# Reordering the Vector-engine schedule of the Householder tridiagonalisation step, with scalar entries and sign taken one step ahead

A Trainium2 kernel in raw Bass, reviewed for correctness before it was run.

## The reference

~~~python
import numpy as np
import jax
import jax.numpy as jnp
def _softmax(x, axis=-1):
    return jax.nn.softmax(x, axis=axis)
def _gelu(x):
    return jax.nn.gelu(x, approximate=True)
def _silu(x):
    return jax.nn.silu(x)
def _sigmoid(x):
    return jax.nn.sigmoid(x)
def _layernorm(x, axis=-1, eps=1e-05):
    m = jnp.mean(x, axis=axis, keepdims=True)
    v = jnp.var(x, axis=axis, keepdims=True)
    return (x - m) / jnp.sqrt(v + eps)
def _scatter_add(tgt, idx, src, axis=0):
    return tgt.at[idx].add(src)
def _segment_sum(src, seg, n):
    return jax.ops.segment_sum(src, seg, n)
kernel_name = 'mk_adj_preln_d2_adj_r2_d65c6b'
def setup_inputs(seed: int=0):
    np.random.seed(seed)
    _w = jnp.asarray
    def _rec_inputs():
        import jax
        import jax.numpy as jnp
        _gk = jax.random.key(seed)
        x = -7.135e-05 + 1 * jax.random.normal(jax.random.fold_in(_gk, 1), (128, 120, 512), jnp.float32)
        _a = jax.random.bernoulli(jax.random.fold_in(_gk, 2), 0.0666667, (120, 120))
        _a = jnp.logical_or(_a, jnp.swapaxes(_a, -1, -2))
        _af = _a.astype(jnp.float32)
        _d = jnp.maximum(_af.sum(-1), 1.0) ** (-0.5)
        _af = _af * _d[..., :, None] * _d[..., None, :]
        adj = _af
        return (x, adj)
    x, adj = _rec_inputs()
    def _L0_gnn_setup():
        import jax, jax.numpy as jnp
        import numpy as np
        B, N, D_IN, HID, D_OUT = (64, 120, 512, 128, 512)
        BN_EPS = 1e-05
        def _pw_conv(x, w, b):
            return jnp.einsum('bcl,oc->bol', x, w) + b[None, :, None]
        def _maxpool2(x):
            Bx, C, L = x.shape
            return x.reshape(Bx, C, L // 2, 2).max(axis=-1)
        key = jax.random.key(seed)
        ks = jax.random.split(key, 12)
        feats = jax.random.normal(ks[0], (B, N, D_IN), jnp.float32)
        R = jax.random.uniform(ks[1], (N, N), jnp.float32)
        A = 0.5 * (R + R.T) * (1.0 - jnp.eye(N, dtype=jnp.float32))
        s = lambda fan: 1.0 / np.sqrt(fan)
        return {'features': feats, 'A': A, 'W1': jax.random.normal(ks[2], (D_IN, HID), jnp.float32) * s(D_IN), 'b1': jnp.zeros((HID,), jnp.float32), 'W2': jax.random.normal(ks[3], (HID, D_OUT), jnp.float32) * s(HID), 'b2': jnp.zeros((D_OUT,), jnp.float32), 'g_w': jax.random.normal(ks[4], (HID, N), jnp.float32) * s(N), 'g_b': jnp.zeros((HID,), jnp.float32), 'th_w': jax.random.normal(ks[5], (HID, N), jnp.float32) * s(N), 'th_b': jnp.zeros((HID,), jnp.float32), 'ph_w': jax.random.normal(ks[6], (HID, N), jnp.float32) * s(N), 'ph_b': jnp.zeros((HID,), jnp.float32), 'wo_w': jax.random.normal(ks[7], (N, HID), jnp.float32) * s(HID), 'wo_b': jnp.zeros((N,), jnp.float32), 'bn_gamma': jax.random.normal(ks[8], (N,), jnp.float32), 'bn_beta': jnp.zeros((N,), jnp.float32), 'bn_mean': jnp.zeros((N,), jnp.float32), 'bn_var': jnp.ones((N,), jnp.float32)}
    _L0_gnn_all = _L0_gnn_setup()
    _L0_gnn_in = {k: v for k, v in _L0_gnn_all.items() if k in ('W1', 'b1', 'W2', 'b2', 'g_w', 'g_b', 'th_w', 'th_b', 'ph_w', 'ph_b', 'wo_w', 'wo_b', 'bn_gamma', 'bn_beta', 'bn_mean', 'bn_var')}
    del _L0_gnn_all
    def _L1_gnn_setup():
        import jax, jax.numpy as jnp
        import numpy as np
        DIM = 199
        K_HOP = 3
        def _khop_support(n, k):
            A = np.eye(n, dtype=np.float64)
            idx = np.arange(n)
            A[idx, (idx + 1) % n] = 1.0
            A[(idx + 1) % n, idx] = 1.0
            S = np.linalg.matrix_power(A, k)
            return (S > 0).astype(np.float32)
        key = jax.random.key(seed)
        kx, kk = jax.random.split(key)
        batch, n, f = (128, DIM, 512)
        x = jax.random.normal(kx, (batch, n, f), dtype=jnp.float32)
        support = jnp.asarray(_khop_support(n, K_HOP))
        limit = float(np.sqrt(6.0 / (n + n)))
        kernel = jax.random.uniform(kk, (n, n), minval=-limit, maxval=limit, dtype=jnp.float32)
        bias = jnp.zeros((f,), dtype=jnp.float32)
        return {'x': x, 'support': support, 'kernel': kernel, 'bias': bias}
    _L1_gnn_all = _L1_gnn_setup()
    _L1_gnn_in = {k: v for k, v in _L1_gnn_all.items() if k in ('bias',)}
    del _L1_gnn_all
    return {'x': x, 'adj': adj, 'L0_gnn_W1': _L0_gnn_in['W1'], 'L0_gnn_b1': _L0_gnn_in['b1'], 'L0_gnn_W2': _L0_gnn_in['W2'], 'L0_gnn_b2': _L0_gnn_in['b2'], 'L0_gnn_g_w': _L0_gnn_in['g_w'], 'L0_gnn_g_b': _L0_gnn_in['g_b'], 'L0_gnn_th_w': _L0_gnn_in['th_w'], 'L0_gnn_th_b': _L0_gnn_in['th_b'], 'L0_gnn_ph_w': _L0_gnn_in['ph_w'], 'L0_gnn_ph_b': _L0_gnn_in['ph_b'], 'L0_gnn_wo_w': _L0_gnn_in['wo_w'], 'L0_gnn_wo_b': _L0_gnn_in['wo_b'], 'L0_gnn_bn_gamma': _L0_gnn_in['bn_gamma'], 'L0_gnn_bn_beta': _L0_gnn_in['bn_beta'], 'L0_gnn_bn_mean': _L0_gnn_in['bn_mean'], 'L0_gnn_bn_var': _L0_gnn_in['bn_var'], 'L1_gnn_bias': _L1_gnn_in['bias']}
def reference(x, adj, L0_gnn_W1, L0_gnn_b1, L0_gnn_W2, L0_gnn_b2, L0_gnn_g_w, L0_gnn_g_b, L0_gnn_th_w, L0_gnn_th_b, L0_gnn_ph_w, L0_gnn_ph_b, L0_gnn_wo_w, L0_gnn_wo_b, L0_gnn_bn_gamma, L0_gnn_bn_beta, L0_gnn_bn_mean, L0_gnn_bn_var, L1_gnn_bias):
    import jax
    import jax.numpy as jnp
    def _L0_gnn_ref(features, A, W1, b1, W2, b2, g_w, g_b, th_w, th_b, ph_w, ph_b, wo_w, wo_b, bn_gamma, bn_beta, bn_mean, bn_var):
        import jax, jax.numpy as jnp
        import numpy as np
        B, N, D_IN, HID, D_OUT = (64, 120, 512, 128, 512)
        BN_EPS = 1e-05
        def _pw_conv(x, w, b):
            return jnp.einsum('bcl,oc->bol', x, w) + b[None, :, None]
        def _maxpool2(x):
            Bx, C, L = x.shape
            return x.reshape(Bx, C, L // 2, 2).max(axis=-1)
        degv = A.sum(axis=0) + A.sum(axis=1) - jnp.diagonal(A)
        dinv = jax.lax.stop_gradient(degv ** (-0.5))
        Lap = jnp.diag(degv) - A
        Ln = dinv[:, None] * Lap * dinv[None, :]
        _, U = jnp.linalg.eigh(Ln)
        agg = jnp.einsum('vn,bvd->bnd', U, features)
        h = jax.nn.relu(agg @ W1 + b1)
        out = h @ W2 + b2
        x = out
        g_x = _maxpool2(_pw_conv(x, g_w, g_b)).transpose(0, 2, 1)
        theta_x = _pw_conv(x, th_w, th_b).transpose(0, 2, 1)
        phi_x = _maxpool2(_pw_conv(x, ph_w, ph_b))
        f = jnp.einsum('blc,bcm->blm', theta_x, phi_x)
        f_div_C = jax.nn.softmax(f, axis=-1)
        y = jnp.einsum('blm,bmc->blc', f_div_C, g_x).transpose(0, 2, 1)
        w_y = _pw_conv(y, wo_w, wo_b)
        inv_std = (bn_var + BN_EPS) ** (-0.5)
        w_y = (w_y - bn_mean[None, :, None]) * (inv_std * bn_gamma)[None, :, None] + bn_beta[None, :, None]
        z = w_y + x
        return jnp.einsum('nv,bvd->bnd', U, z) + z
    def _L1_gnn_ref(x, support, kernel, bias):
        import jax, jax.numpy as jnp
        import numpy as np
        DIM = 199
        K_HOP = 3
        def _khop_support(n, k):
            A = np.eye(n, dtype=np.float64)
            idx = np.arange(n)
            A[idx, (idx + 1) % n] = 1.0
            A[(idx + 1) % n, idx] = 1.0
            S = np.linalg.matrix_power(A, k)
            return (S > 0).astype(np.float32)
        W = support * kernel
        out = jnp.einsum('bnf,nm->bmf', x, W)
        out = out + bias
        return out
    h = jnp.maximum(_layernorm(x, axis=-1), 0.0)
    x = x + _L0_gnn_ref(h, adj, L0_gnn_W1, L0_gnn_b1, L0_gnn_W2, L0_gnn_b2, L0_gnn_g_w, L0_gnn_g_b, L0_gnn_th_w, L0_gnn_th_b, L0_gnn_ph_w, L0_gnn_ph_b, L0_gnn_wo_w, L0_gnn_wo_b, L0_gnn_bn_gamma, L0_gnn_bn_beta, L0_gnn_bn_mean, L0_gnn_bn_var)
    h = jnp.maximum(_layernorm(x, axis=-1), 0.0)
    x = x + _L1_gnn_ref(h, adj, adj, L1_gnn_bias)
    return x
_drawn_inputs = setup_inputs
def setup_inputs(seed=0):
    import zlib
    import numpy as np
    out = dict(_drawn_inputs(seed))
    spreads = {'L0_gnn_b1': (0.0, 0.1),
     'L0_gnn_b2': (0.0, 0.1),
     'L0_gnn_g_b': (0.0, 0.1),
     'L0_gnn_th_b': (0.0, 0.1),
     'L0_gnn_ph_b': (0.0, 0.1),
     'L0_gnn_wo_b': (0.0, 0.1),
     'L0_gnn_bn_beta': (0.0, 0.1),
     'L0_gnn_bn_mean': (0.0, 0.1),
     'L0_gnn_bn_var': (1.0, 0.2),
     'L1_gnn_bias': (0.0, 0.1)}
    factors = {}
    for name, (base, spread) in spreads.items():
        noise = np.random.default_rng([zlib.crc32(name.encode()), seed]).standard_normal(out[name].shape)
        drawn = base * np.exp(spread * noise) if base else spread * noise
        out[name] = jnp.asarray(drawn.astype(out[name].dtype))
    for name, factor in factors.items():
        out[name] = (out[name] * factor).astype(out[name].dtype)
    return out
~~~

## The kernel before

This version passed the check below.

Parts that the change does not touch are left out, as marked.

~~~python
import concourse.bass as bass
from concourse import mybir
from contextlib import ExitStack
def spectral_attention_mix(
    nc, x, adj, W1, b1, W2, b2, g_w, g_b, th_w, th_b, ph_w, ph_b,
    wo_w, wo_b, bn_gamma, bn_beta, bn_mean, bn_var, l1_bias, out,
):
    F32 = mybir.dt.float32
    ALU = mybir.AluOpType
    ACT = mybir.ActivationFunctionType
    AX = mybir.AxisListType
    B, N, D = x.shape
    H = W1.shape[1]
    C = g_w.shape[0]
    M = D // 2
    KC = D // 128
    MC = M // 128
    NA = N + 1
    EPS = 1e-5
    STEPS = N - 2
    HALF = N // 2
    F = 8
    PASSES = 5
    LO, HI = -0.0113, 2.0127
    GRID = (HI - LO) / (N * F)
    LEAF = N // 8
    TOL = 8 * 2.0 ** -24 * 1.27
    SCALE = 2.0 ** 30
    ROUNDS = 7
    PER = (N - 1) // ROUNDS
    ctx = ExitStack()
    with ctx:
        def sb(name, shape):
            return ctx.enter_context(nc.sbuf_tensor(name, shape, F32))
        def sem(name):
            return ctx.enter_context(nc.semaphore(name))
        bank = [ctx.enter_context(nc.psum_tensor(f"bank{i}", [128, 512], F32)) for i in range(8)]
        ones = sb("ones", [128, 128])
        ident = sb("ident", [128, 128])
        ident15 = sb("ident15", [128, 128])
        after = sb("after", [128, 2 * N + 1])
# ... lines 42 to 61 left out
        U = sb("U", [N, N])
        UTI = sb("UTI", [NA, N])
        VT = sb("VT", [C, N])
# ... lines 65 to 95 left out
        A = sb("A", [N, N])
        onehot = sb("onehot", [N, 2, N])
        masks = sb("masks", [N, 2, 2, N])
        ar = sb("ar", [N, 2, N])
        lap = sb("lap", [N, N])
        rn = sb("rn", [N, N])
        ub = sb("ub", [N, N])
        c10 = sb("c10", [N, 2])
        junk4 = sb("junk4", [N, N])
        junk2 = sb("junk2", [N, N])
        junk3 = sb("junk3", [N, N])
        tb = sb("tb", [N, N])
        junk = sb("junk", [N, N])
        A1 = sb("A1", [N, N])
        sc = sb("sc", [N, 40])
        acol = sb("acol", [N, 1])
        ucol = sb("ucol", [N, 2])
        Db = sb("Db", [N, N])
        Eb = sb("Eb", [N, N])
        ne2 = sb("ne2", [N, N])
        ne2r = sb("ne2r", [N, N])
        DD = sb("DD", [N, N, 2])
# ... lines 118 to 133 left out
        S = sb("S", [N, N])
        QT = sb("QT", [N, N])
# ... lines 136 to 138 left out
        IB = sb("IB", [N, NA])
# ... lines 140 to 145 left out
        pow_in = sem("pow_in")
        hot_ready = sem("hot_ready")
        a_ready = sem("a_ready")
        norm2_ready = sem("norm2_ready")
        norm_ready = sem("norm_ready")
        p_ready = sem("p_ready")
        u_ready = sem("u_ready")
        qu_done = sem("qu_done")
        Q_ready = sem("Q_ready")
        row0_done = sem("row0_done")
        t_done = sem("t_done")
        sum_ready = sem("sum_ready")
        mean_ready = sem("mean_ready")
        ssq_ready = sem("ssq_ready")
        r1_done = sem("r1_done")
        masks_ready = sem("masks_ready")
        P_kept = sem("P_kept")
        xl_loaded = [sem(f"xl_loaded{i}") for i in range(2)]
        x_loaded = [sem(f"x_loaded{i}") for i in range(4)]
        h_ready = sem("h_ready")
        hT_done = sem("hT_done")
        hT_ready = sem("hT_ready")
        P_done = sem("P_done")
        P_ready = sem("P_ready")
        h1_done = sem("h1_done")
        h1_ready = sem("h1_ready")
        x2_done = sem("x2_done")
        x2_ready = sem("x2_ready")
        phi_done = sem("phi_done")
        phi_pooled = sem("phi_pooled")
        g_done = sem("g_done")
        g_pooled = sem("g_pooled")
        q_done = sem("q_done")
        q_ready = sem("q_ready")
        vg_done = sem("vg_done")
        vg_ready = sem("vg_ready")
        f_done = sem("f_done")
        nmax_ready = sem("nmax_ready")
        exp_done = sem("exp_done")
        inv_ready = sem("inv_ready")
        p_ready2 = sem("p_ready2")
        pT_done = sem("pT_done")
        pT_ready = sem("pT_ready")
        r_done = sem("r_done")
        xp_ready = sem("xp_ready")
        st1_done = sem("st1_done")
        mv1_ready = sem("mv1_ready")
        nm1_ready = sem("nm1_ready")
        st2_done = sem("st2_done")
        mv2_ready = sem("mv2_ready")
        nm2_ready = sem("nm2_ready")
        hp_ready = sem("hp_ready")
        mix_done = sem("mix_done")
        out_added = sem("out_added")
        out_saved = [sem(f"out_saved{i}") for i in range(2)]
        mx_ready = sem("mx_ready")
        pool_ln = sem("pool_ln")
        U4 = 4
        FIRST, LAST = 4, B + 3
        TURNS = (B - 1 - FIRST) // U4
        AFTER = FIRST + U4 * TURNS
        class Batch:
            def __init__(self, j, n):
                self.j, self.n = j, n
            def exists(self):
                return self.j is not None or 0 <= self.n < B
            def plus(self, k):
                return Batch(self.j, self.n + k)
            def count(self, times=1, more=0):
                whole = times * (self.n + 1) + more
                return whole if self.j is None else self.j * (U4 * times) + whole
            def turn(self, slots, by=16):
                whole = by * (self.n // slots + 1)
                return whole if self.j is None else self.j * (U4 // slots * by) + whole
            def of(self, a):
                return a[self.n] if self.j is None else a[bass.ds(self.j * U4 + self.n, 1)].rearrange("a n d -> (a n) d")
        def arrived(t, s):
            return (t - s) * 8 + 16
        def wait(eng, event, value):
            if not isinstance(value, int) or value > 0:
                eng.wait_ge(event, value)
        def steps(eng, body, first=0):
            for s in range(first, FIRST):
                body(Batch(None, s))
            with eng.Fori(0, TURNS) as j:
                for u in range(U4):
                    body(Batch(j, FIRST + u))
            for s in range(AFTER, LAST):
                body(Batch(None, s))
        block = ctx.enter_context(nc.Block())
        CONSTS = 17
        LOADS = 19
        HH = 18
        mark = {}
        @block.vector
        def _(dve):
            at = {"base": 0, "n": 0, "i": None, "per": 0}
            def here():
                if at["i"] is None:
                    return at["base"] + at["n"]
                return at["i"] * at["per"] + (at["base"] + at["n"])
            def step(ins):
                at["n"] += 1
                ins.then_inc(v, 1)
            def link(ins):
                step(ins)
                dve.wait_ge(v, here())
            def settle():
                dve.wait_ge(v, here())
            def looped(count, per, body):
                start = at["base"] + at["n"]
                with dve.Fori(0, count) as i:
                    at.update(base=start, n=0, i=i, per=per)
                    body(i)
                    assert at["n"] == per, (at["n"], per)
                at.update(base=start + count * per, n=0, i=None, per=0)
            def ttr(out_, a, b, acc, first=0.0):
                return dve.tensor_tensor_reduce(out=out_, in0=a, in1=b, scale=1.0, scalar=first,
                                                op0=ALU.mult, op1=ALU.add, accum_out=acc)
            def stt(out_, a, s_, b, op0, op1):
                return dve.scalar_tensor_tensor(out=out_, in0=a, scalar=s_, in1=b, op0=op0, op1=op1)
            def c1(k, w=1):
                return sc[:, k:k + w]
            I_N = ident[0:N, 0:N]
            AT = bank[0][0:N, 0:N]
            dve.wait_ge(const, CONSTS)
            dve.wait_ge(loaded, 16 * LOADS)
            dve.tensor_copy(QT[:, :], I_N)
            dve.memset(ra[:, :], 0.0)
            dve.memset(rb[:, :], 0.0)
            step(dve.tensor_tensor(mixW[0:N, :], adj_s[:, :], adj_s[:, :], op=ALU.mult))
            dve.tensor_scalar(c1(13), nodes[:, 4:5], EPS, None, ALU.add).then_inc(pow_in, 1)
            step(dve.tensor_reduce(c1(4), adj_s[:, :], AX.X, ALU.add))
            dve.wait_ge(pe, 3)
            step(dve.tensor_reduce(c1(5), AT, AX.X, ALU.add))
            step(ttr(junk[:, :], adj_s[:, :], I_N, c1(6)))
            dve.tensor_copy(gwT[:, :], bank[4][0:NA, 0:C])
            step(dve.tensor_copy(phT[:, :], bank[5][0:NA, 0:C]))
            link(dve.tensor_tensor(tb[:, :], adj_s[:, :], AT, op=ALU.add))
            link(dve.tensor_scalar(tb[:, :], tb[:, :], 0.5, None, ALU.mult))
            link(dve.tensor_tensor(c1(7), c1(4), c1(5), op=ALU.add))
            dve.tensor_tensor(c1(8), c1(7), c1(6), op=ALU.subtract).then_inc(pow_in, 1)
            dve.wait_ge(pow_in, 2)
            link(stt(lap[:, :], I_N, c1(8), tb[:, :], ALU.mult, ALU.subtract))
            dve.wait_ge(powed, 2)
            link(dve.tensor_scalar(junk[:, :], I_N, c1(9), None, ALU.mult))
            mark['diag'] = here()
            link(dve.tensor_tensor(c1(15), nodes[:, 1:2], c1(14), op=ALU.mult))
            step(dve.tensor_scalar(wos[:, :], wo_s[:, :], c1(15), None, ALU.mult))
            link(dve.tensor_tensor(c1(16), nodes[:, 0:1], nodes[:, 3:4], op=ALU.subtract))
            step(stt(IB[:, N:NA], c1(16), c1(15), nodes[:, 2:3], ALU.mult, ALU.add))
            step(dve.tensor_copy(IB[:, 0:N], I_N))
            dve.wait_ge(pe, 4)
            settle()
            stt(A[:, :], lap[:, :], c1(9), bank[1][0:N, 0:N], ALU.mult, ALU.mult).then_inc(a_ready, 1)
            dve.wait_ge(a_ready, 1)
            def take_row(k, s, src):
                dve.wait_ge(masks_ready, k + 1)
                link(dve.tensor_tensor(ar[:, s, :], src, masks[:, s, 0, :], op=ALU.mult))
                ttr(junk[:, :], ar[:, s, :], ar[:, s, :], c1(s), 1e-30).then_inc(norm2_ready, 1)
            def take_column(s):
                step(ttr(junk2[:, :], ar[:, s, :], I_N, acol[:, :]))
            def update_Q(k, s, first=False):
                if not first:
                    dve.wait_ge(Q_ready, k)
                dve.wait_ge(qu_done, k + 1)
                stt(QT[:, :], bank[1][0:N, 0:N], c10[:, s:s + 1], QT[:, :], ALU.mult, ALU.add).then_inc(Q_ready, 1)
            def reflect(k, s, first):
                Au, a, u, r1 = bank[3][0:N, 0:N], ar[:, s, :], ub[:, :], bank[2][0:N, 0:N]
                alpha = ar[:, s, bass.ds(k + 1, 1)]
                settle()
                step(dve.tensor_scalar(c1(2), alpha, 0.0, 2.0, ALU.is_ge, ALU.mult))
                signs = here()
                if not first:
                    update_Q(k - 1, 1 - s, isinstance(k, int))
                dve.wait_ge(v, signs)
                dve.wait_ge(norm_ready, k + 1)
                link(stt(c1(3), c1(2), -1.0, c1(5), ALU.add, ALU.mult))
                dve.wait_ge(hot_ready, k + 2)
                stt(ucol[:, s:s + 1], onehot[:, 1 - s, 0:1], c1(3), acol[:, :], ALU.mult, ALU.add).then_inc(u_ready, 1)
                step(stt(c1(4), alpha, c1(3), c1(s), ALU.mult, ALU.add))
                c_there = here()
                step(stt(u, masks[:, s, 1, :], c1(3), a, ALU.mult, ALU.add))
                dve.wait_ge(v, c_there)
                step(dve.reciprocal(c1(7), c1(4)))
                settle()
                step(dve.tensor_scalar(c1(9), ub[:, bass.ds(k + 1, 1)], c1(7), None, ALU.mult))
                dve.wait_ge(u_ready, k + 1)
                step(dve.tensor_scalar(c10[:, s:s + 1], ucol[:, s:s + 1], c1(7), -1.0, ALU.mult, ALU.mult))
                dve.wait_ge(p_ready, k + 1)
                link(ttr(junk3[:, :], Au, u, c1(6)))
                link(dve.tensor_scalar(c1(8), c1(6), c1(7), 0.5, ALU.mult, ALU.mult))
                link(stt(tb[:, :], u, c1(8), Au, ALU.mult, ALU.subtract))
                step(dve.tensor_scalar(c1(10), tb[:, bass.ds(k + 1, 1)], c1(7), None, ALU.mult))
                dve.wait_ge(r1_done, k + 1)
                link(stt(rn[:, :], tb[:, :], c1(9), r1, ALU.mult, ALU.add))
                link(stt(rn[:, :], u, c1(10), rn[:, :], ALU.mult, ALU.add))
                take_row(k + 1, 1 - s, rn[:, :])
                step(ttr(junk4[:, :], tb[:, :], I_N, c1(11)))
                column = here()
                take_column(1 - s)
                step(stt(A1[:, :], tb[:, :], c10[:, s:s + 1], A[:, :], ALU.mult, ALU.subtract))
                dve.wait_ge(v, column)
                link(dve.tensor_scalar(c1(12), c1(11), c1(7), None, ALU.mult))
                stt(A[:, :], u, c1(12), A1[:, :], ALU.mult, ALU.subtract).then_inc(a_ready, 1)
            dve.wait_ge(row0_done, 1)
            take_row(0, 0, bank[0][0:N, 0:N])
            take_column(0)
            reflect(0, 0, True)
            reflect(1, 1, False)
            start = at["base"] + at["n"]
            with dve.Fori(2, STEPS - 1, 2) as i:
                for s in range(2):
                    at.update(base=start + (s - 2) * HH, n=0, i=i, per=HH)
                    reflect(i + s, s, False)
                    assert at["n"] == HH, at["n"]
            at.update(base=start + (STEPS - 2) * HH, n=0, i=None, per=0)
            settle()
            update_Q(STEPS - 1, 1)
            dve.wait_ge(a_ready, STEPS + 1)
            step(dve.tensor_tensor(tb[:, :], A[:, :], I_N, op=ALU.mult))
            step(dve.tensor_tensor(rn[:, :], A[:, :], ident[0:N, 1:N + 1], op=ALU.mult))
            mark['tridiagonal'] = here()
            dve.wait_ge(t_done, 1)
            step(dve.tensor_copy(Db[:, :], bank[6][0:N, 0:N]))
            link(dve.tensor_copy(Eb[:, :], bank[7][0:N, 0:N]))
            step(dve.tensor_copy(DD[:, :, 0], Db[:, :]))
            step(dve.tensor_copy(DD[:, :, 1], Db[:, ::-1]))
            link(dve.tensor_tensor(ne2[:, :], Eb[:, :], Eb[:, :], op=ALU.mult))
            link(dve.tensor_scalar(ne2[:, :], ne2[:, :], 1e-20, -1.0, ALU.max, ALU.mult))
            link(dve.tensor_copy(ne2r[:, 0:N - 1], ne2[:, 0:N - 1][:, ::-1]))
            STEP, LOW = c1(22), c1(23)
            def sturm_counts():
                step(dve.tensor_tensor(
                    Dl[:, :, :, :].rearrange("p i s f -> p (i s) f"),
                    DD[:, 0:HALF, :].rearrange("p i s -> p (i s)").unsqueeze(2).broadcast_to([N, N, F]),
                    lam[:, :].unsqueeze(1).broadcast_to([N, N, F]), op=ALU.subtract))
                settle()
                link(dve.tensor_copy(Qt[:, 0, :, :], Dl[:, 0, :, :]))
                for i in range(1, HALF):
                    link(dve.reciprocal(rq[:, :, :], Qt[:, i - 1, :, :]))
                    step(stt(Qt[:, i, 0, :], rq[:, 0, :], ne2[:, i - 1:i], Dl[:, i, 0, :], ALU.mult, ALU.add))
                    link(stt(Qt[:, i, 1, :], rq[:, 1, :], ne2[:, N - 1 - i:N - i], Dl[:, i, 1, :], ALU.mult, ALU.add))
                link(dve.reciprocal(rq[:, 0, :], Qt[:, HALF - 1, 0, :]))
                link(stt(Qt[:, HALF - 1, 1, :], rq[:, 0, :], ne2[:, HALF - 1:HALF], Qt[:, HALF - 1, 1, :], ALU.mult, ALU.add))
                link(dve.tensor_scalar(Qt[:, :, :, :], Qt[:, :, :, :], 0.0, None, ALU.is_lt))
                link(dve.tensor_reduce(cnt[:, :], Qt[:, :, :, :].rearrange("p i s f -> p f (i s)"), AX.X, ALU.add))
            link(dve.tensor_scalar(lam[:, :], grid[0:N, :], GRID, LO, ALU.mult, ALU.add))
            sturm_counts()
            link(dve.tensor_tensor(spread[:, :, :], ident[0:N, 0:N].unsqueeze(1).broadcast_to([N, F, N]),
                                   cnt[:, :].unsqueeze(2).broadcast_to([N, F, N]), op=ALU.mult))
            mark['spread'] = here()
            for s in range(2):
                dve.wait_ge(pe, 5 + s)
                step(dve.tensor_scalar(spread[:, s * F // 2:(s + 1) * F // 2, :],
                                       bank[6 + s][0:N, 0:F * N // 2].rearrange("p (f n) -> p f n", f=F // 2),
                                       jcol[0:N, :], 0.0, ALU.is_le, ALU.add, accum_out=c1(24 + s)))
            settle()
            link(dve.tensor_tensor(c1(26), c1(24), c1(25), op=ALU.add))
            step(dve.tensor_scalar(LOW, c1(26), GRID, LO, ALU.mult, ALU.add))
            link(dve.memset(STEP, GRID / F))
            def refine(p):
                settle()
                link(dve.tensor_scalar(lam[:, :], fvec[0:N, :], STEP, LOW, ALU.mult, ALU.add))
                sturm_counts()
                link(dve.tensor_scalar(cnt[:, :], cnt[:, :], jcol[0:N, :], 0.0, ALU.is_le, ALU.add, accum_out=c1(24)))
                link(stt(LOW, c1(24), STEP, LOW, ALU.mult, ALU.add))
                step(dve.tensor_scalar(STEP, STEP, 1.0 / F, None, ALU.mult))
            looped(PASSES, 3 * HALF + 7, refine)
            settle()
            link(stt(c1(27), STEP, F / 2.0, LOW, ALU.mult, ALU.add))
            step(dve.tensor_scalar(dlv[:, :, :], DD[:, :, :], c1(27), SCALE, ALU.subtract, ALU.mult))
            step(dve.tensor_scalar(Eb[:, :], Eb[:, :], SCALE, None, ALU.mult))
            step(dve.tensor_scalar(ne2[:, :], ne2[:, :], SCALE * SCALE, None, ALU.mult))
            link(dve.tensor_scalar(ne2r[:, 0:N - 1], ne2r[:, 0:N - 1], SCALE * SCALE, None, ALU.mult))
            step(stt(piv[:, 0, :], dlv[:, 0, :], 0.0, dlv[:, 0, :], ALU.is_equal, ALU.add))
            step(stt(pq[:, 1, :], dlv[:, 0, :], 0.0, dlv[:, 0, :], ALU.is_equal, ALU.add))
            def pivots(r):
                settle()
                for k in range(PER):
                    i = r * PER + k
                    link(dve.reciprocal(rq[:, :, 0], pq[:, 1, :]))
                    step(stt(pq[:, 0, 0:1], rq[:, 0, 0:1], ne2[:, bass.ds(i, 1)],
                             dlv[:, bass.ds(i + 1, 1), 0], ALU.mult, ALU.add))
                    link(stt(pq[:, 0, 1:2], rq[:, 1, 0:1], ne2r[:, bass.ds(i, 1)],
                             dlv[:, bass.ds(i + 1, 1), 1], ALU.mult, ALU.add))
                    link(stt(pq[:, 1, :], pq[:, 0, :], 0.0, pq[:, 0, :], ALU.is_equal, ALU.add))
                    step(dve.tensor_copy(piv[:, bass.ds(i + 1, 1), :].rearrange("p a s -> p (a s)"), pq[:, 1, :]))
            looped(ROUNDS, 5 * PER, pivots)
            settle()
            up, down = piv[:, :, 0], piv[:, ::-1, 1]
            link(dve.tensor_tensor(zu[:, :], up, down, op=ALU.add))
            link(dve.tensor_tensor(zu[:, :], zu[:, :], dlv[:, :, 0], op=ALU.subtract))
# ... lines 439 to 442 left out
            link(stt(hot[:, :], z[:, :], 1.0, zu[:, :], ALU.is_equal, ALU.mult))
            step(dve.reciprocal(ra[:, 0:N - 1], up[:, 0:N - 1]))
            link(dve.reciprocal(rb[:, 1:N], down[:, 1:N]))
            step(stt(ra[:, 0:N - 1], ra[:, 0:N - 1], -1.0, Eb[:, 0:N - 1], ALU.mult, ALU.mult))
            link(stt(rb[:, 1:N], rb[:, 1:N], -1.0, Eb[:, 0:N - 1], ALU.mult, ALU.mult))
# ... lines 448 to 452 left out
            link(dve.tensor_tensor(z[:, :], z[:, :], hot[:, :], op=ALU.subtract))
            ttr(junk[:, :], z[:, :], z[:, :], c1(18)).then_inc(pow_in, 1)
            dve.wait_ge(powed, 3)
            link(dve.tensor_scalar(z[:, :], z[:, :], c1(19), None, ALU.mult))
# ... lines 457 to 461 left out
            lo_, hi_ = slice(LEAF - 1, 7 * LEAF, LEAF), slice(LEAF, 7 * LEAF + 1, LEAF)
            link(dve.tensor_scalar(t7(1), Eb[:, lo_], 0.0, 2.0, ALU.is_ge, ALU.mult))
            link(dve.tensor_scalar(t7(1), t7(1), 1.0, None, ALU.subtract))
            step(dve.tensor_tensor(t7(2), t7(1), Eb[:, lo_], op=ALU.mult))
# ... lines 466 to 468 left out
            link(dve.tensor_tensor(t7(5), piv[:, lo_, 1][:, ::-1], t7(2), op=ALU.subtract))
            step(dve.reciprocal(t7(4), t7(4)))
            link(dve.reciprocal(t7(5), t7(5)))
            link(dve.tensor_tensor(t7(4), t7(4), t7(5), op=ALU.add))
            link(dve.tensor_tensor(t7(4), t7(4), t7(2), op=ALU.mult))
# ... lines 474 to 481 left out
            step(dve.tensor_scalar(t7(7), t7(7), 1.0, None, ALU.subtract))
            link(dve.tensor_scalar(c1(31), z[:, 0:1], 0.0, 2.0, ALU.is_ge, ALU.mult))
            link(dve.tensor_scalar(c1(31), c1(31), 1.0, None, ALU.subtract))
            def choose(out_, flag, a, b):
# ... lines 486 to 494 left out
            for k, q in ((2, 0), (6, 2)):
                link(dve.tensor_tensor(c1(33), quarters[:, q:q + 1], quarters[:, q + 1:q + 2], op=ALU.is_ge))
                choose(c1(34), c1(33), cut(10, k - 1), cut(10, k + 1))
                choose(cut(10, k), cut(6, k), cut(7, k), c1(34))
            link(dve.tensor_tensor(c1(33), k7[:, 9, 0:1], k7[:, 9, 1:2], op=ALU.is_ge))
            choose(c1(34), c1(33), cut(10, 2), cut(10, 6))
            choose(c1(35), cut(6, 4), cut(7, 4), c1(34))
            link(dve.tensor_scalar(z[:, :], z[:, :], c1(35), None, ALU.mult))
            mark['z'] = here()
            dve.wait_ge(pe, 7)
            step(dve.tensor_copy(S[:, :], bank[0][0:N, 0:N]))
            mark['s'] = here()
            dve.wait_ge(pe, 8)
            step(dve.tensor_copy(U0[:, :], bank[2][0:N, 0:N]))
            step(dve.tensor_copy(UT0[:, :], bank[3][0:N, 0:N]))
            mark['u0'] = here()
            dve.wait_ge(pe, 9)
            step(stt(NSw[:, :], bank[0][0:N, 0:N], -0.5, ident15[0:N, 0:N], ALU.mult, ALU.add))
            mark['ns'] = here()
            dve.wait_ge(pe, 10)
            step(dve.tensor_copy(U[:, :], bank[1][0:N, 0:N]))
            step(dve.tensor_tensor(UTI[0:N, :], I_N, bank[2][0:N, 0:N], op=ALU.add))
            mark['u'] = here()
            dve.wait_ge(pe, 11)
            settle()
            step(dve.tensor_copy(VT[:, :], bank[0][0:C, 0:N]))
            step(dve.tensor_copy(UTI[:, :], bank[3][0:NA, 0:N]))
            mark['weights'] = here()
            settle()
            def norm_stats(b, src, st, mv, st_done, mv_ready):
                dve.bn_stats(st[:, b.n % 2, :], src).then_inc(st_done, 1)
# ... lines 526 to 541 left out
            def vector_step(a):
# ... lines 543 to 546 left out
                if c.exists():
                    s = c.n % 2
                    dve.wait_ge(exp_done, c.count(2))
                    dve.reciprocal(rinv[:, s, :], rsum[:, s, :]).then_inc(inv_ready, 1)
                    dve.wait_ge(inv_ready, c.count())
                    for k in range(KC):
                        last = dve.tensor_scalar(p2[:, s, k, :], p2[:, s, k, :], rinv[:, s, k:k + 1], None, ALU.mult)
                    last.then_inc(p_ready2, 1)
                if d.exists():
                    s = d.n % 2
                    dve.wait_ge(mix_done, d.count())
                    if d.j is not None or d.n >= 2:
                        dve.wait_ge(out_saved[s], d.plus(-2).turn(2))
                    dve.tensor_tensor(o2[:, s, :], bank[7][0:N, :], xp[:, s, :], op=ALU.add).then_inc(out_added, 1)
# ... lines 561 to 574 left out
        def _(sp):
            def load(dst, src):
                sp.dma_start(dst, src).then_inc(loaded, 16)
            def column(a):
                return a.rearrange("(n a) -> n a", a=1)
            load(adj_s[:, :], adj)
            for j, a in enumerate((wo_b, bn_gamma, bn_beta, bn_mean, bn_var)):
                load(nodes[:, j:j + 1], column(a))
            load(wo_s[:, :], wo_w)
            for dst, w, bias in ((gwb, g_w, g_b), (phb, ph_w, ph_b), (thb, th_w, th_b)):
                load(dst[:, 0:N], w)
                load(dst[:, N:NA], column(bias))
            load(w1_s[:, :, :], W1.rearrange("(k p) h -> p k h", p=128))
            load(w2_s[:, :], W2)
            load(b1_s[:, :], column(b1))
            load(b2_s[:, :], b2.partition_broadcast(N))
            for i in range(2):
# ... lines 592 to 596 left out
            with sp.Fori(2, B - 1, 2) as i:
                for s in range(2):
                    sp.wait_ge(h_ready, i + s - 1)
                    sp.dma_start(xl[:, s, :], x[bass.ds(i + s, 1)].rearrange("a n d -> (a n) d")).then_inc(xl_loaded[s], 16)
            for i in range(4):
                load_x(Batch(None, i))
# ... lines 603 to 614 left out
        def _(pool):
# ... lines 616 to 623 left out
            pool.memset(perD[:, 1:2], -1.0 / D).then_inc(const, 1)
            pool.memset(ident[:, :], 0.0).then_inc(const0, 1)
            pool.memset(ident15[:, :], 0.0).then_inc(const0, 1)
            pool.memset(after[:, :], 1.0).then_inc(const0, 1)
            pool.memset(spike[:, :], 0.0).then_inc(const0, 1)
            pool.memset(below[:, :], 1.0).then_inc(const0, 1)
            pool.wait_ge(const0, 5)
            pool.affine_select(out=ident[:, :], in_=ident[:, :], compare_op=ALU.not_equal, fill=1.0,
                               base=0, pattern=[[-1, 128]], channel_multiplier=1).then_inc(const, 1)
            pool.affine_select(out=ident15[:, :], in_=ident15[:, :], compare_op=ALU.not_equal, fill=1.5,
                               base=0, pattern=[[-1, 128]], channel_multiplier=1).then_inc(const, 1)
            pool.affine_select(out=after[:, :], in_=after[:, :], compare_op=ALU.is_ge, fill=0.0,
                               base=-N - 1, pattern=[[1, 2 * N + 1]], channel_multiplier=0).then_inc(const, 1)
            pool.affine_select(out=spike[:, :], in_=spike[:, :], compare_op=ALU.not_equal, fill=1.0,
                               base=-N - 1, pattern=[[1, 2 * N + 1]], channel_multiplier=0).then_inc(const, 1)
            pool.affine_select(out=below[:, :], in_=below[:, :], compare_op=ALU.is_gt, fill=0.0,
                               base=0, pattern=[[-1, N]], channel_multiplier=1).then_inc(const, 1)
            for dst, first, pattern, mult in ((jcol, 0, [[0, 1]], 1), (grid, 1, [[1, F]], F), (fvec, 1, [[1, F]], 0)):
                pool.iota(dst[:, :], pattern=pattern, base=first, channel_multiplier=mult,
                          allow_small_or_imprecise_dtypes=True).then_inc(const, 1)
            def power(dst, src, e, n, counted):
# ... lines 645 to 694 left out
        def _(act):
            act.preload_act_table(ACT.Exp)
            act.wait_ge(const, CONSTS)
            def select_row(k, s):
                act.activation(onehot[:, s, :], ident[0:N, bass.ds(k, 1)].broadcast_to([N, N]), ACT.Copy).then_inc(hot_ready, 1)
            def select_entries(k, s):
                act.activation(masks[:, s, 0, :], after[0:N, bass.ds(N - k, N)], ACT.Copy)
                act.activation(masks[:, s, 1, :], spike[0:N, bass.ds(N - k, N)], ACT.Copy).then_inc(masks_ready, 1)
            def sum_batch(t, s):
                act.wait_ge(xl_loaded[s], arrived(t, s))
# ... lines 705 to 709 left out
            def keep_product(t, s):
                act.wait_ge(P_done, t + 1)
                act.activation(P_all[:, bass.ds(t * H, H)], bank[5][0:N, 0:H], ACT.Copy).then_inc(P_kept, 1)
            def keep_transpose(t, s):
                act.wait_ge(hT_done, t + 1)
                act.activation(hT[:, s, :], bank[4][:, 0:KC * N], ACT.Copy).then_inc(hT_ready, 1)
            def normalise(t, s):
                act.wait_ge(nm1_ready, t * 4 + 4)
                act.activation(h2[:, s, :], xl[:, s, :], ACT.Relu, bias=ln1[:, s, 2:3], scale=ln1[:, s, 1:2]).then_inc(h_ready, 1)
            def beside_step(k, s, first=False):
                if not first or k >= 2:
                    keep_transpose(k - 2, s)
                sum_batch(k, s)
                act.wait_ge(r1_done, k + 1)
                select_row(k + 2, s)
                if not first or k >= 1:
                    normalise(k - 1, 1 - s)
                if not first or k >= 3:
                    keep_product(k - 3, 1 - s)
                sum_squares(k, s)
# ... lines 730 to 757 left out
            def take_product(a):
                if a.exists():
                    wait(act, h1_done, a.count(more=-2))
                    at = a.n * H if a.j is None else a.j * (U4 * H) + a.n * H
                    act.activation(P_s[:, a.n % 2, :], P_all[:, bass.ds(at, H)], ACT.Copy).then_inc(P_ready, 1)
            act.wait_ge(P_kept, B)
            take_product(Batch(None, 0))
# ... lines 765 to 796 left out
        def _(te):
# ... lines 798 to 800 left out
            te.wait_ge(loaded, 16 * LOADS)
            te.transpose(bank[0][0:N, 0:N], adj_s[:, :], ident[0:N, 0:N]).then_inc(pe, 1)
            te.transpose(bank[4][0:NA, 0:C], gwb[:, :], ident[:, :]).then_inc(pe, 1)
            te.transpose(bank[5][0:NA, 0:C], phb[:, :], ident[:, :]).then_inc(pe, 1)
            te.wait_ge(v, mark['diag'])
            mm(bank[1][0:N, 0:N], ones[0:N, 0:N], junk[:, :]).then_inc(pe, 1)
            def reflect(k, s):
                te.wait_ge(a_ready, k + 1)
                te.wait_ge(hot_ready, k + 2)
                mm(bank[2][0:N, 0:N], onehot[:, 1 - s, :], A[:, :]).then_inc(r1_done, 1)
                te.wait_ge(u_ready, k + 1)
                mm(bank[3][0:N, 0:N], ucol[:, s:s + 1].broadcast_to([N, N]), A[:, :]).then_inc(p_ready, 1)
                rotate(k, s, isinstance(k, int) and k == 0)
            def rotate(k, s, first=False):
                if not first:
                    te.wait_ge(Q_ready, k)
                mm(bank[1][0:N, 0:N], ucol[:, s:s + 1].broadcast_to([N, N]), QT[:, :]).then_inc(qu_done, 1)
            def product(t, s):
                te.wait_ge(hT_ready, t + 1)
                if not (isinstance(t, int) and t == 0):
                    te.wait_ge(P_kept, t)
                for k in range(KC):
                    last = te.matmul(bank[5][0:N, 0:H], hT[:, s, k * N:(k + 1) * N], w1_s[:, k, :], start=k == 0, stop=k == KC - 1)
                last.then_inc(P_done, 1)
            def transpose(t, s):
                te.wait_ge(h_ready, t + 1)
                if not (isinstance(t, int) and t == 0):
                    te.wait_ge(hT_ready, t)
                for k in range(KC):
                    last = te.transpose(bank[4][:, k * N:(k + 1) * N], h2[:, s, k * 128:(k + 1) * 128], ident[0:N, 0:N])
                last.then_inc(hT_done, 1)
            te.wait_ge(hot_ready, 1)
            te.wait_ge(a_ready, 1)
            mm(bank[0][0:N, 0:N], onehot[:, 0, :], A[:, :]).then_inc(row0_done, 1)
            reflect(0, 0)
            reflect(1, 1)
# ... lines 837 to 842 left out
            te.wait_ge(v, mark['tridiagonal'])
            mm(bank[6][0:N, 0:N], ones[0:N, 0:N], tb[:, :])
            mm(bank[7][0:N, 0:N], ones[0:N, 0:N], rn[:, :]).then_inc(t_done, 1)
            with te.Fori(STEPS, B - 1, 2) as i:
                for s in range(2):
# ... lines 848 to 856 left out
            te.wait_ge(v, mark['z'])
            te.transpose(bank[0][0:N, 0:N], z[:, :], ident[0:N, 0:N]).then_inc(pe, 1)
            te.wait_ge(v, mark['s'])
            mm(bank[2][0:N, 0:N], QT[:, :], S[:, :])
# ... lines 861 to 870 left out
            def tensor_step(a):
# ... lines 872 to 891 left out
                if c.exists():
                    te.wait_ge(p_ready2, c.count())
                    for m in range(MC):
                        for k in range(KC):
                            last = te.transpose(bank[4 + m][:, k * 128:(k + 1) * 128],
                                                p2[:, c.n % 2, k, m * 128:(m + 1) * 128], ident[:, :])
                        last.then_inc(pT_done, 1)
                if a.exists():
# ... lines 900 to 915 left out
_INS = ['x', 'adj', 'L0_gnn_W1', 'L0_gnn_b1', 'L0_gnn_W2', 'L0_gnn_b2', 'L0_gnn_g_w', 'L0_gnn_g_b', 'L0_gnn_th_w',
        'L0_gnn_th_b', 'L0_gnn_ph_w', 'L0_gnn_ph_b', 'L0_gnn_wo_w', 'L0_gnn_wo_b', 'L0_gnn_bn_gamma',
        'L0_gnn_bn_beta', 'L0_gnn_bn_mean', 'L0_gnn_bn_var', 'L1_gnn_bias']
_OUTS = [((128, 120, 512), 'float32')]
def kernel(**inputs):
# ... lines 921 to 926 left out
    for name in _INS:
        a = _np.ascontiguousarray(inputs[name])
        arrays[f"in_{name}_dram"] = a
        args.append(nc.dram_tensor(f"in_{name}_dram", a.shape, _mybir.dt.from_np(a.dtype), kind="ExternalInput").ap())
    for i, (shape, dtype) in enumerate(_OUTS):
        dt = _mybir.dt.from_np(_np.dtype(dtype))
        args.append(nc.dram_tensor(f"out_{i}_dram", shape, dt, kind="ExternalOutput").ap())
# ... lines 934 to 937 left out
~~~

## The change

The change shortens the Vector engine's critical path in each of the 118 Householder steps. The pivot entry, the unit column and the sign factor for step k+1 are extracted at the end of step k into `c1(20)`, `c1(21)` and `c1(2)`, so the next step can form `ucol` as soon as the norm arrives. The deferred `QT` update and the mask wait move into the time the Tensor engine spends on `p`. The separate wait on `r1_done` is dropped because another wait is meant to cover it, and the one on `hot_ready` because the Vector engine no longer reads `onehot`.

~~~diff
--- before.py
+++ after.py
@@ -234,9 +234,9 @@
                 body(Batch(None, s))
         block = ctx.enter_context(nc.Block())
         CONSTS = 17
         LOADS = 19
-        HH = 18
+        HH = 20
         mark = {}
         @block.vector
         def _(dve):
             at = {"base": 0, "n": 0, "i": None, "per": 0}
@@ -299,59 +299,64 @@
             settle()
             stt(A[:, :], lap[:, :], c1(9), bank[1][0:N, 0:N], ALU.mult, ALU.mult).then_inc(a_ready, 1)
             dve.wait_ge(a_ready, 1)
             def take_row(k, s, src):
-                dve.wait_ge(masks_ready, k + 1)
                 link(dve.tensor_tensor(ar[:, s, :], src, masks[:, s, 0, :], op=ALU.mult))
                 ttr(junk[:, :], ar[:, s, :], ar[:, s, :], c1(s), 1e-30).then_inc(norm2_ready, 1)
-            def take_column(s):
+            def take_entries(k, s):
                 step(ttr(junk2[:, :], ar[:, s, :], I_N, acol[:, :]))
+                step(dve.tensor_copy(c1(20), ar[:, s, bass.ds(k + 1, 1)]))
+                step(dve.tensor_copy(c1(21), ident[0:N, bass.ds(k + 1, 1)]))
+            def take_sign():
+                step(dve.tensor_scalar(c1(2), c1(20), 0.0, 2.0, ALU.is_ge, ALU.mult))
             def update_Q(k, s, first=False):
                 if not first:
                     dve.wait_ge(Q_ready, k)
                 dve.wait_ge(qu_done, k + 1)
                 stt(QT[:, :], bank[1][0:N, 0:N], c10[:, s:s + 1], QT[:, :], ALU.mult, ALU.add).then_inc(Q_ready, 1)
             def reflect(k, s, first):
                 Au, a, u, r1 = bank[3][0:N, 0:N], ar[:, s, :], ub[:, :], bank[2][0:N, 0:N]
-                alpha = ar[:, s, bass.ds(k + 1, 1)]
-                settle()
-                step(dve.tensor_scalar(c1(2), alpha, 0.0, 2.0, ALU.is_ge, ALU.mult))
-                signs = here()
-                if not first:
-                    update_Q(k - 1, 1 - s, isinstance(k, int))
-                dve.wait_ge(v, signs)
                 dve.wait_ge(norm_ready, k + 1)
                 link(stt(c1(3), c1(2), -1.0, c1(5), ALU.add, ALU.mult))
-                dve.wait_ge(hot_ready, k + 2)
-                stt(ucol[:, s:s + 1], onehot[:, 1 - s, 0:1], c1(3), acol[:, :], ALU.mult, ALU.add).then_inc(u_ready, 1)
-                step(stt(c1(4), alpha, c1(3), c1(s), ALU.mult, ALU.add))
+                stt(ucol[:, s:s + 1], c1(21), c1(3), acol[:, :], ALU.mult, ALU.add).then_inc(u_ready, 1)
+                step(stt(c1(4), c1(20), c1(3), c1(s), ALU.mult, ALU.add))
                 c_there = here()
                 step(stt(u, masks[:, s, 1, :], c1(3), a, ALU.mult, ALU.add))
                 dve.wait_ge(v, c_there)
-                step(dve.reciprocal(c1(7), c1(4)))
+                link(dve.reciprocal(c1(7), c1(4)))
+                step(stt(c1(9), c1(20), c1(3), c1(7), ALU.add, ALU.mult))
+                if not first:
+                    update_Q(k - 1, 1 - s, isinstance(k, int))
+                dve.wait_ge(masks_ready, k + 2)
+                dve.wait_ge(u_ready, k + 1)
                 settle()
-                step(dve.tensor_scalar(c1(9), ub[:, bass.ds(k + 1, 1)], c1(7), None, ALU.mult))
-                dve.wait_ge(u_ready, k + 1)
+                dve.wait_ge(p_ready, k + 1)
+                step(ttr(junk3[:, :], Au, u, c1(6)))
+                pair = here()
                 step(dve.tensor_scalar(c10[:, s:s + 1], ucol[:, s:s + 1], c1(7), -1.0, ALU.mult, ALU.mult))
-                dve.wait_ge(p_ready, k + 1)
-                link(ttr(junk3[:, :], Au, u, c1(6)))
+                dve.wait_ge(v, pair)
                 link(dve.tensor_scalar(c1(8), c1(6), c1(7), 0.5, ALU.mult, ALU.mult))
                 link(stt(tb[:, :], u, c1(8), Au, ALU.mult, ALU.subtract))
+                step(stt(rn[:, :], tb[:, :], c1(9), r1, ALU.mult, ALU.add))
                 step(dve.tensor_scalar(c1(10), tb[:, bass.ds(k + 1, 1)], c1(7), None, ALU.mult))
-                dve.wait_ge(r1_done, k + 1)
-                link(stt(rn[:, :], tb[:, :], c1(9), r1, ALU.mult, ALU.add))
+                settle()
                 link(stt(rn[:, :], u, c1(10), rn[:, :], ALU.mult, ALU.add))
                 take_row(k + 1, 1 - s, rn[:, :])
                 step(ttr(junk4[:, :], tb[:, :], I_N, c1(11)))
                 column = here()
-                take_column(1 - s)
+                take_entries(k + 1, 1 - s)
                 step(stt(A1[:, :], tb[:, :], c10[:, s:s + 1], A[:, :], ALU.mult, ALU.subtract))
-                dve.wait_ge(v, column)
+                dve.wait_ge(v, column + 2)
+                take_sign()
                 link(dve.tensor_scalar(c1(12), c1(11), c1(7), None, ALU.mult))
                 stt(A[:, :], u, c1(12), A1[:, :], ALU.mult, ALU.subtract).then_inc(a_ready, 1)
             dve.wait_ge(row0_done, 1)
+            dve.wait_ge(masks_ready, 1)
             take_row(0, 0, bank[0][0:N, 0:N])
-            take_column(0)
+            take_entries(0, 0)
+            settle()
+            take_sign()
+            settle()
             reflect(0, 0, True)
             reflect(1, 1, False)
             start = at["base"] + at["n"]
             with dve.Fori(2, STEPS - 1, 2) as i:
~~~

## The check

The check is the build for the chip, then a run in the instruction-level simulator with its race detector on. The run must end, and the outputs must be finite and agree with the reference within bounds. The ways it can end:

A. it passes
B. a data race: two accesses to the same memory (SBUF, PSUM or DRAM) that nothing orders, a PSUM bank conflict among them
C. a semaphore race: a wait that different increments can meet, or an increment or clear that is not ordered with a wait and can change what the wait sees
D. deadlock or hang: instructions wait on each other for ever, whether the build finds the cycle, the simulator stops, or the run times out
E. NaN or inf turns up in an output or on the way
F. wrong values: finite, but they differ from the reference by more than the check allows
G. a read of memory that was never written or still holds another tile's data, or an access out of bounds
H. the build refuses the kernel: no space, an operand or instruction that the hardware rules do not allow, or a check of the builder such as low-precision accumulation
I. the chip stops the program with an error

## The review, before the run

**Step count.** `here()` must follow the real increments of `v`. One `reflect` now counts c3, c4, u, c7, c9 (5). Then come c6, `c10`, c8, tb (9), and rn, c1(10), rn, ar (13). Then come junk4, acol, c20, c21, A1, sign, c12 (20). This equals `HH = 20`, and the loop asserts it. The base after the loop is `start + (STEPS - 2) * HH`, which covers 116 looped steps, so later marks shift consistently. `column` is taken after junk4, so `column + 2` means acol and c20 are done. That is what `take_sign` needs, and c11 is older still.

**Removed `r1_done` wait.** `rn` reads bank 2 after only `dve.wait_ge(p_ready, k + 1)`. The Tensor engine issues r1(k) before p(k), and matmuls complete in order. The passing version already relied on this: bank 6 is read after `t_done`, which only the bank 7 matmul raises. r1(k+1) waits for `a_ready`, raised by the last instruction of step k, so bank 2 is not overwritten early.

**Removed `hot_ready` wait.** The Vector engine no longer reads `onehot`; it uses `ident[0:N, bass.ds(k + 1, 1)]`, the same unit column. The Tensor engine keeps its own wait.

**`ucol` reuse.** Slot s is now written before `update_Q(k - 1)`. Its last reader is qu(k-2). `update_Q(k - 2)` in step k-1 waited `qu_done` ≥ k-1, so that read is over. The Vector engine's own read of `ucol` still follows `wait_ge(u_ready, k + 1)`.

**Moved `update_Q`.** It reads `c10[:, 1 - s]`, and step k writes `c10[:, s]` only afterwards. `Q_ready` k now comes after `norm_ready` k+1. Its visible waiter on another engine, rotate(k), already follows p(k), which needs `u_ready` k+1 and hence the same norm. `qu_done` k is raised by rotate(k-1), whose own wait is for `Q_ready` k-1. No new cycle appears, and bank 1 stays guarded by `Q_ready`.

**Moved mask wait (least trusted, since the call sites of `select_entries` are not shown).** Step k reads `masks[:, s, 1, :]` under the value k+1 awaited in step k-1, or under the explicit wait for 1 before step 0. `take_row(k + 1)` is covered by k+2. The last value is 119, as before. Between the new and old positions the Vector engine raises nothing but `v`. No mark is set in this region that another engine could use for a wait inside the loop. Waiting earlier therefore cannot starve the Scalar engine.

**Same-engine dependencies.**
- c2, c20, c21 and acol are complete at the `link` on c12; for step 0 the two `settle()` calls do this.
- c4 is awaited by `c_there`, c7 by `link`, and u and c9 by `settle()`.
- c6 is awaited by `pair`, and `c10` by the `link` on c8.
- The first rn and c1(10) are awaited by `settle()` before the second rn.
- `A` reaches the A1 read through `a_ready`, the Tensor engine and `p_ready`.
- The write of u follows a completed c3, which is behind the old read of u by the `A` update.

**Bounds and initialisation.** At k=117 the look-ahead reads column 119 of `ar` (width 120) and of `ident` (width 128). Columns 20 and 21 of the 40-wide `sc` do not collide with any column in use during the loop in the code shown.

**Operand rules.** Each Vector instruction has at most one PSUM tensor input, and all operands start at partition 0.

**Numerics.** c9 was `ub[k+1] * c7`. Since `ub[k+1]` is 1·c3 + alpha, `(c20 + c3) * c7` is the same value. The sign and unit column are exact copies, so the results should match the earlier version.

The remaining doubt is a hidden dependency in the Scalar or Pool code that is not shown.

A 89%, B 4%, C 1%, D 3%, E 0.5%, F 1.5%, G 0.5%, H 0.5%, I 0%.

Forecast: A

## The result

The version passed the check.

## Which parts matter

Each of these was run through the same check:

- the change without its part at lines 315 to 326 (from `alpha = ar[:, s, bass.ds(k + 1, 1)]`) of the kernel before: was refused by the build ("AssertionError: 21 /   line 947, in kernel: spectral_attention_mix(nc, *args) /   line 240, in spectral_attention_mix: @block.vector")
- the change without its part at lines 330 to 341 (from `step(dve.reciprocal(c1(7), c1(4)))`) of the kernel before: failed with a data race ("RaceCondition: Single-core race (core 0) / READ(masks) without proper synchronization with prior op WRITE(masks) which is Activation instruction #5, but this READ is only synchronized with Activation instructions through #4. / Prior Instruction I-2939 : ACT Activation out=[dt.float32@masks_set+240:[[480, 120], [1, 120]]] in=[dt.float32@after_set+119:[[241, 120], [1, 120]], 0, 1, 0] func=ActivationFunctionType.Copy ")

## Why

The change moves waits and drops two of those on other engines. As far as the printed lines show, it holds because each access that lost its old wait is either covered by another or gone.

**Mask wait.** `take_row` lost `dve.wait_ge(masks_ready, k + 1)`. For the row of step k+1 that meant the value k+2, and `reflect` now awaits exactly that earlier, in `dve.wait_ge(masks_ready, k + 2)`. The same wait covers the later read of `masks[:, s, 1, :]` in step k+1. Step 0 has its own `dve.wait_ge(masks_ready, 1)`.

The second run with a part left out decides this. It restored the old text from the reciprocal to the first `rn` update, so neither wait for the next masks remained, and it failed with a race on `masks`. The reported write is at offset 240, which is slot 1, entry 0. Its source is `after` at offset 119, and `N - k` = 119 gives k = 1. So it is the mask that `take_row(1, 1, ...)` reads inside `reflect(0, 0, True)`.

That run also lost the moved `update_Q` call. The race came first, so it says nothing about that call.

**Count of `v`.** One `reflect` raises `v` 20 times:
- c3, c4, u, c7, c9 make 5;
- c6, `c10`, c8, tb make 9;
- the first `rn`, c1(10), the second `rn`, `ar` make 13;
- `junk4`, `acol`, c20, c21, A1, the sign, c12 make 20.

`HH = 20` matches. The run that restored the old start of `reflect` was refused with 21, because the sign was then computed at both ends. That run shows the count check works and nothing about ordering.

**`r1_done` dropped.** The first `rn` update reads bank 2 after `dve.wait_ge(p_ready, k + 1)`. In `reflect` of the Tensor engine the r1 matmul stands before the p matmul, so p's completion implies r1's. Had p been issued first, the dropped wait would have been needed (not run).

**`hot_ready` dropped.** `ucol` now uses `c1(21)`, a copy of an `ident` column, so the Vector engine no longer reads `onehot`. Keeping `onehot` as the operand without the wait would have left that read without its own wait (not run).

**`ucol` written before `update_Q(k - 1)`.** On the Tensor engine, slot s was last read by the rotation of step k-2. `update_Q` of step k-1 is for k-2 and waits `qu_done` at k-1, so that rotation is finished. The order needs the two slots; with one, the rotation of step k-1 could still be reading (not run).

**No cycle through the moved `update_Q`.** In Vector order, `u_ready` k+1 is raised first and `update_Q(k - 1)` then waits for `qu_done` k. In Tensor order, the rotation of step k-1 stands before r1 and p of step k, and its own wait is for `Q_ready` k-1. In the lines shown, the Vector engine therefore waits for something that does not need its later instructions.

**Look-ahead scalars.** `dve.wait_ge(v, column + 2)` covers `junk4`, `acol` and c20 before `take_sign()`. The `link` on c12 then completes the sign and c21 before the next step. `column + 1` would have ended at `acol` and left the c20 copy unordered (not run).

**Numbers.** c9 was `ub[k+1] * c7`. At that column the spike is 1, so `ub` there is c3 + alpha, and `(c20 + c3) * c7` is the same quantity.

The evidence does not separate the `ucol`, `r1_done` and look-ahead arguments, which no omitted-part run tested one by one. The calls of `select_entries` and the norm producer lie in lines left out.

## On a chip

Reading bank 2 after `p_ready` alone needs matmuls to complete in issue order on silicon; the Trainium skill's page "TensorE: Matmul & The Clock Gate" says they do. Whether the reordering saves time on a chip rests on nothing shown.

## The review in hindsight

The forecast was right. Two steps carried it: the count of `v` ("This equals `HH = 20`, and the loop asserts it") and the pairing of the moved mask wait ("`take_row(k + 1)` is covered by k+2").

Both omitted-part runs failed at just these places. One was refused with 21 in place of 20, and the other raced on `masks`. The place named as least trusted is therefore one where the change does depend on a single wait.

The dropped `r1_done` was closed by the order of the two matmuls in the Tensor engine's `reflect`, and `ucol` by counting `qu_done` across two slots. Neither was tested separately, but both follow from printed lines. No real flaw shows.

## What to carry to other kernels

When a wait moves out of a helper, write down the value it stood for at each call, including the first call before the loop, and find the line that now awaits that value. Here one moved wait was all that ordered a read against another engine's write. Where a software count mirrors semaphore increments, recount a whole trip after every reordering. Before dropping a wait because a later instruction of the same producer is already awaited, check that this producer completes its instructions in issue order (matmuls do, DMAs on one queue do not), that the awaited increment sits on that later instruction itself, and that nothing overwrites the data before the read.
